# A change to a kernel

A Trainium2 kernel in raw Bass. Each change is traced through the code before it is run; then its result is given, and at the end why.

## The inputs

From the reference program:

~~~python
kernel_name = 'mk_conv_seq_d4_conv_nchw256_r4_bf6723'
~~~

The reference program's inputs, by name, type and shape:

~~~text
x: float32 [16, 64, 32, 32]
L0_conv_w_qkv: float32 [768, 64]
L0_conv_w_proj: float32 [64, 256]
L0_conv_b_proj: float32 [64]
L0_conv_g1: float32 [64]
L0_conv_beta1: float32 [64]
L0_conv_g2: float32 [64]
L0_conv_beta2: float32 [64]
L0_conv_w1: float32 [256, 64]
L0_conv_b1: float32 [256]
L0_conv_w2: float32 [64, 256]
L0_conv_b2: float32 [64]
L1_conv_w1: float32 [64, 64, 3, 3]
L1_conv_g1: float32 [64]
L1_conv_b1: float32 [64]
L1_conv_m1: float32 [64]
L1_conv_v1: float32 [64]
L1_conv_w2: float32 [64, 64, 3, 3]
L1_conv_g2: float32 [64]
L1_conv_b2: float32 [64]
L1_conv_m2: float32 [64]
L1_conv_v2: float32 [64]
L2_conv_weight: float32 [1, 64, 1, 1]
L2_conv_bias: float32 [1, 64, 1, 1]
L3_conv_ln_w: float32 [64]
L3_conv_ln_b: float32 [64]
L3_conv_W_in: float32 [256, 64]
L3_conv_conv_w: float32 [128, 4]
L3_conv_conv_b: float32 [128]
L3_conv_W_x: float32 [36, 128]
L3_conv_W_dt: float32 [128, 4]
L3_conv_b_dt: float32 [128]
L3_conv_A_log: float32 [128, 16]
L3_conv_Dp: float32 [128]
L3_conv_W_out: float32 [64, 128]
~~~

## The kernel

This version passes the check below. Parts that the changes do not touch are left out, as marked.

~~~python
from contextlib import ExitStack
import concourse.bass as bass
from concourse import mybir
ALU = mybir.AluOpType
ACT = mybir.ActivationFunctionType
F32 = mybir.dt.float32
BF16 = mybir.dt.bfloat16
AX_X = mybir.AxisListType.X
P = 128
NB, C, IMG = 16, 64, 32
S = IMG * IMG
HALF = S // 2
# ... lines 13 to 18 left out
GROUPS = HEADS // GH
SCALE = float(DH) ** -0.5
KB = S // P
# ... lines 22 to 24 left out
def layer_norm_phase(nc, sem, x_d, gain, shift, mean_m, out_d):
    with ExitStack() as ctx:
        sb = lambda name, shape, dt=F32: ctx.enter_context(nc.sbuf_tensor(name, shape, dt))
# ... lines 28 to 59 left out
        def _(pe):
            pe.wait_ge(consts_in, 3 * DMA)
            with pe.Fori(0, ROUNDS) as i:
                for u in range(FLIGHT):
                    pe.wait_ge(x_in[u // 2], 2 * (i + 1) * DMA)
                    pe.wait_ge(ln_done, FLIGHT * i + u + 1)
                    for h in range(2):
                        m = nc.tensor.matmul(stats[u][:, h * HALF:(h + 1) * HALF], mm[:], x[:, u, h * HALF:(h + 1) * HALF],
                                             start=True, stop=True)
                    m.then_inc(mean_done, 1)
                for u in range(FLIGHT):
                    pe.wait_ge(sq_done, FLIGHT * i + u + 1)
                    for h in range(2):
                        m = nc.tensor.matmul(stats[u][:, h * HALF:(h + 1) * HALF], mm[:], sq[:, u, h * HALF:(h + 1) * HALF],
# ... lines 74 to 76 left out
        def _(act):
# ... lines 78 to 80 left out
            with act.Fori(0, ROUNDS) as i:
# ... lines 82 to 84 left out
                for u in range(FLIGHT):
# ... lines 86 to 89 left out
                    nc.scalar.activation(rstd[:, u, :], rstd[:, u, :], ACT.Exp, scale=-0.5).then_inc(rstd_done, 1)
        @block.vector
        def _(dve):
            nc.vector.memset(eps[:], EPS).then_inc(eps_set, 1)
            dve.sem_inc(xc_done, FLIGHT)
            dve.sem_inc(xhat_done, FLIGHT)
            dve.wait_ge(consts_in, 3 * DMA)
            with dve.Fori(0, ROUNDS) as i:
                for u in range(FLIGHT):
                    dve.wait_ge(mean_done, FLIGHT * i + u + 1)
                    nc.vector.tensor_tensor(xc[:, u, :], x[:, u, :], stats[u][:], ALU.subtract).then_inc(xc_done, 1)
                for u in range(FLIGHT):
                    dve.wait_ge(rstd_done, FLIGHT * i + u + 1)
                    dve.wait_ge(xn_free, FLIGHT * i + u + 1)
                    nc.vector.tensor_tensor(xn[:, u, :], xc[:, u, :], rstd[:, u, :], ALU.mult).then_inc(xhat_done, 1)
                    dve.wait_ge(xhat_done, FLIGHT * i + u + 1 + FLIGHT)
                    nc.vector.tensor_scalar(xn[:, u, :], xn[:, u, :], gb[:, 0:1], gb[:, 1:2], ALU.mult, ALU.add).then_inc(xn_done, 1)
        @block.gpsimd
        def _(pool):
            pool.sem_inc(xn_free, FLIGHT)
            with pool.Fori(0, ROUNDS) as i:
                for u in range(FLIGHT):
                    pool.wait_ge(xn_done, FLIGHT * i + u + 1)
                    pool.dma_start(ov[bass.ds(FLIGHT * i + u, 1)].rearrange("a p s -> (a p) s"), xn[:, u, :])\
                        .then_inc(stored[u // 2], DMA)
                    if u % 2:
                        pool.wait_ge(stored[u // 2], 2 * (i + 1) * DMA)
                        pool.sem_inc(xn_free, 2)
def attention_phase(nc, sem, xn_d, wqkvT, ident_bf, attn_d):
    NG = NB * GROUPS
    STEPS = 2 * KB
    LATE = 5
    POOL_ADDS = (1, 2, 4, 6, 7)
    ONTO, ADDED, ADDED_BEFORE = 3, 5, 6
    SUMMED = len(POOL_ADDS)
# ... lines 125 to 133 stand in the diff
        ahead = kind in MADE_AHEAD or (kind == "turn" and which == 0) or (kind == "max" and s >= LATE)
        if stage == "lead":
            return ahead
        return not ahead if stage == "last" else True
    def period_units(stage):
        found, at = [], 0
        for s in range(STEPS):
            plan = [("max", h) for h in (0, 1)] + extra.get(s, []) + [("max", h) for h in (2, 3)]
            for kind, which in plan:
                if executed(stage, kind, which, s):
                    found.append((s, kind, which, at % SLOTS))
                at += 1
        return found
    UNITS = {stage: period_units(stage) for stage in ("lead", "first", "mid", "last")}
    N_MAX = {stage: sum(u[1] == "max" for u in us) for stage, us in UNITS.items()}
    N_EXTRA = {stage: len(us) - N_MAX[stage] for stage, us in UNITS.items()}
    def stage_before(stage, grp):
        if stage == "first":
            return "lead"
        return "first" if isinstance(grp, int) and grp == 1 else "mid"
    def counted_before(n, grp):
        if isinstance(grp, int) and grp <= 0:
            return n["lead"] * (grp + 1)
        return n["lead"] + n["first"] + n["mid"] * (grp - 1)
    def unit_count(stage, grp, unit):
        is_max = unit[1] == "max"
        same = [u for u in UNITS[stage] if (u[1] == "max") == is_max]
        return counted_before(N_MAX if is_max else N_EXTRA, grp) + same.index(unit) + 1
    def unit_of(stage, kind, which, s=None):
        return next(u for u in UNITS[stage] if u[1:3] == (kind, which) and s in (None, u[0]))
    def same_bank_before(stage, grp, unit):
        at = UNITS[stage].index(unit)
        for u in reversed(UNITS[stage][:at]):
            if u[3] == unit[3]:
                return stage, grp, u
        if stage == "lead":
            return None
        was = stage_before(stage, grp)
        return was, grp - 1, [u for u in UNITS[was] if u[3] == unit[3]][-1]
    with ExitStack() as ctx:
        sb = lambda name, shape, dt=F32: ctx.enter_context(nc.sbuf_tensor(name, shape, dt))
        ps = lambda name, shape: ctx.enter_context(nc.psum_tensor(name, shape, F32))
        xn = sb("at_xn", [P, S])
        w = sb("at_w", [P, 3 * INNER])
        ident = sb("at_ident", [P, P], BF16)
        ones = sb("at_ones", [P, P])
        ones_bf = sb("at_ones_bf", [P, P], BF16)
        QT = sb("at_QT", [P, 2, S])
        KT = sb("at_KT", [P, 2, S])
        QH = sb("at_QH", [P, 2, S], BF16)
        KH = sb("at_KH", [P, 2, S], BF16)
        V = sb("at_V", [P, 2, KB, P])
        probs = sb("at_probs", [P, KB, GH, HALF])
        prob_sums = sb("at_prob_sums", [P, 2, GH, HALF])
        pmax = sb("at_pmax", [P, KB, GH, 2])
# ... lines 189 to 195 stand in the diff
        O = ps("at_O", [P, HALF])
        names = ("consts_in", "consts_set", "xn_in", "max_ready", "max_done", "extra_ready", "extra_done", "cast_done",
                 "negm_done", "sc_ready", "exp_done", "pv_done", "pool_sums", "raw_done", "den_ready", "add_ready", "block_added", "lden_done",
                 "rden_done", "v_ready", "v_done", "od_free")
        (consts_in, consts_set, xn_in, max_ready, max_done, extra_ready, extra_done, cast_done, negm_done, sc_ready,
         exp_done, pv_done, pool_sums, raw_done, den_ready, add_ready, block_added, lden_done, rden_done,
         v_ready, v_done, od_free) = (sem(f"at_{n}") for n in names)
        att_stored = [sem(f"at_att_stored{n}") for n in range(2)]
        block = ctx.enter_context(nc.Block())
        def hs(h):
            return slice(h * HALF, (h + 1) * HALF)
        def blk(k):
            return slice(k * P, (k + 1) * P)
        def head(h):
            return slice(h * DH, (h + 1) * DH)
        CASTS = (("q", 0), ("k", 0), ("k", 1), ("q", 1))
        def casts(grp, kind, which):
            return 4 * (grp + 1) + CASTS.index((kind, which)) + 1
        def v_halves(grp, half):
            return 2 * (grp + 1) + half + 1
        def image_loop(eng, period):
            period(0, 0, "first")
            period(1, 1, "mid")
            with eng.Fori(0, 2) as i:
                for g in range((NB // 2 - 1) * GROUPS):
                    period((NB // 2 - 1) * GROUPS * i + GROUPS + g, g % GROUPS, "mid")
            period(NG - 2, 0, "mid")
            period(NG - 1, 1, "last")
        @block.sync
        def _(sp):
            for rows in (slice(0, C), slice(C, P)):
                sp.dma_start(w[rows, :], wqkvT).then_inc(consts_in, DMA)
            sp.dma_start(ident[:], ident_bf).then_inc(consts_in, DMA)
            def load_x(b):
                for rows in (slice(0, C), slice(C, P)):
                    sp.dma_start(xn[rows, :], xn_d[bass.ds(b, 1)].rearrange("a c s -> (a c) s")).then_inc(xn_in, DMA)
            def store(b, g, half):
                sp.wait_ge(od_free, 2 * (GROUPS * b + g) + half + 1)
                sp.dma_start(attn_d[bass.ds(b, 1), g * P:(g + 1) * P, hs(half)].rearrange("a c s -> (a c) s"),
                             att[:, half, :]).then_inc(att_stored[half], DMA)
            def image(b, stage):
                if stage != "first":
                    store(b - 1, 1, 1)
                if stage != "last":
                    at = "first" if stage == "first" else "mid"
                    sp.wait_ge(extra_ready, unit_count(at, GROUPS * b, unit_of(at, "q", 1)))
                    sp.wait_ge(v_ready, v_halves(GROUPS * b, 1))
                    load_x(b + 1)
                store(b, 0, 0)
                store(b, 0, 1)
                store(b, 1, 0)
            load_x(0)
            image(0, "first")
            with sp.Fori(0, 2) as i:
                for n in range(NB // 2 - 1):
                    image((NB // 2 - 1) * i + 1 + n, "mid")
            image(NB - 1, "last")
            store(NB - 1, 1, 1)
            for half in range(2):
                sp.wait_ge(att_stored[half], NG * DMA)
        @block.tensor
        def _(pe):
            pe.wait_ge(consts_in, 3 * DMA)
            pe.wait_ge(consts_set, 3)
            def wait_for_bank(stage, grp, unit):
# ... lines 261 to 266 stand in the diff
                    return
                p = par if later == 0 else 1 - par
                for kind, which, at in (("k", 0, 0), ("k", 1, 1), ("q", 1, KB)):
                    if quad == at and heads[0] == 0:
                        pe.wait_ge(cast_done, casts(grp + later - 1, kind, which))
                for h in heads:
                    unit = unit_of(stage, "max", h, s)
                    wait_for_bank(stage, grp, unit)
                    nc.tensor.matmul(ring[:, unit[3], :], QH[head(h), p, blk(quad // 2)], KH[head(h), p, hs(quad % 2)],
                                     start=True, stop=True).then_inc(max_ready, 1)
            def project(stage, grp, par, kind, half):
                if not executed(stage, kind, half, 0):
                    return
                if (kind, half) == ("q", 0) and par == 1:
                    pe.wait_ge(xn_in, (grp + 3) * DMA)
                unit = unit_of(stage, kind, half)
                wait_for_bank(stage, grp, unit)
                n = "qk".index(kind)
                rows = slice(n * C, (n + 1) * C)
                at = n * INNER + (1 - par) * P
                nc.tensor.matmul(ring[:, unit[3], :], w[rows, at:at + P], xn[rows, hs(half)],
                                 start=True, stop=True).then_inc(extra_ready, 1)
            def values_projected(stage, grp, par, half):
                if stage == "last":
                    return
                if stage == "lead" or (stage == "first" and half == 0):
# ... lines 293 to 299 stand in the diff
                    k = half * KB // 2 + n
                    m = nc.tensor.matmul(O[:, blk(n)], xn[rows, blk(k)], w[rows, at:at + P], start=True, stop=True)
                m.then_inc(v_ready, 1)
            def turn(stage, grp, half):
                if not executed(stage, "turn", half, 0):
                    return
                unit = unit_of(stage, "turn", half)
                wait_for_bank(stage, grp, unit)
                pe.wait_ge(negm_done, 2 * (grp + 1 - half) + half + 1)
                for k in range(KB // 2):
                    m = nc.tensor.matmul(ring[:, unit[3], blk(k)], negm[:, half * KB // 2 + k, :, :].rearrange("p h d -> p (h d)"),
                                         ident[:], start=True, stop=True)
                m.then_inc(extra_ready, 1)
            def denominator(src, start, stop):
# ... lines 314 to 321 stand in the diff
                pe.wait_ge(pool_sums, SUMMED * (of_half + 1))
                denominator(prob_sums[:, half, :, :], False, True).then_inc(den_ready, 1)
            def scores(stage, grp, par, s):
                half, kb = divmod(s, KB)
                for h in range(GH):
                    if h % 2 == 0 and not (stage == "first" and s == 0):
                        pe.wait_ge(exp_done, 2 * (STEPS * grp + s - 1) + h // 2 + 1)
                    nc.tensor.matmul(sc[:, h, :], KT[head(h), par, blk(kb)], QT[head(h), par, hs(half)], start=True, stop=False)
                    if kb == 0 and h == 1:
                        at = stage if half else stage_before(stage, grp)
                        pe.wait_ge(extra_done, unit_count(at, grp if half else grp - 1, unit_of(at, "turn", half)))
                    if h % 2:
                        for of in (h - 1, h):
                            row = slice(of * DH, of * DH + 1)
                            m = nc.tensor.matmul(sc[:, of, :], ones_bf[row, :], nrow[row, half, :], start=False, stop=True)
# ... lines 337 to 346 stand in the diff
                    m = nc.tensor.matmul(O[head(h), :], V[:, par, kb, head(h)], probs[:, kb, h, :],
                                         start=(kb == 0), stop=(kb == KB - 1))
                m.then_inc(pv_done, 1)
            def half_before(grp, par, half):
                return (grp, par, 0) if half else (grp - 1, 1 - par, 1)
            def period(grp, par, stage):
                for s in range(STEPS):
                    half, kb = divmod(s, KB)
                    closes = stage != "lead" and not (stage == "first" and half == 0)
                    was_grp, was_par, was_half = half_before(grp, par, half)
# ... lines 357 to 368 stand in the diff
                                values(stage, grp, par, half, k)
                            elif closes:
                                values(stage, was_grp, was_par, was_half, k)
# ... lines 372 to 383 stand in the diff
            image_loop(pe, period)
        @block.scalar
        def _(act):
            nc.scalar.preload_act_table_set("natural_log_exp_and_others")
            def take(stage, grp, unit, to):
                act.wait_ge(extra_ready, unit_count(stage, grp, unit))
                nc.scalar.activation(to, ring[:, unit[3], :], ACT.Copy).then_inc(extra_done, 1)
            def take_raw(grp, half):
                act.wait_ge(pv_done, STEPS * grp + KB * (half + 1))
                if not (isinstance(grp, int) and grp == 0):
                    act.wait_ge(att_stored[half], grp * DMA)
                nc.scalar.activation(att[:, half, :], O[:], ACT.Copy).then_inc(raw_done, 1)
            def reciprocal(of_half):
                act.wait_ge(den_ready, of_half + 1)
                first = isinstance(of_half, int) and of_half == 0
                if not first:
# ... lines 400 to 408 stand in the diff
                                     ACT.Copy).then_inc(v_done, 1)
            def period(grp, par, stage):
                for s in range(STEPS):
                    half, kb = divmod(s, KB)
                    closes = stage != "lead" and not (stage == "first" and half == 0)
                    if stage != "lead":
                        if not (stage == "first" and half == 0):
                            act.wait_ge(pv_done, STEPS * grp + s - KB + 1)
                            if kb == 0 or kb in POOL_ADDS:
                                act.wait_ge(pool_sums, SUMMED * (2 * grp + half - 1) + POOL_ADDS.index(max(kb, 1)) + 1)
                            if kb == ONTO:
                                act.wait_ge(lden_done, 2 * grp + half)
                            if kb == ADDED:
                                act.wait_ge(block_added, DMA * (2 * grp + half))
                        for pair in range(2):
                            act.wait_ge(sc_ready, 2 * (STEPS * grp + s) + pair + 1)
                            two = slice(2 * pair, 2 * pair + 2)
                            nc.scalar.activation(probs[:, kb, two, :].rearrange("p h q -> p (h q)"),
                                                 sc[:, two, :].rearrange("p h q -> p (h q)"), ACT.Exp,
# ... lines 428 to 437 stand in the diff
                        unit = unit_of(stage, kind, which)
                        if kind == "turn":
                            take(stage, grp, unit, nrow[:, which, :])
                        else:
                            take(stage, grp, unit, {"q": QT, "k": KT}[kind][:, 1 - par, hs(which)])
                if stage == "last":
                    take_raw(grp, 1)
                    reciprocal(2 * NG - 1)
            period(-1, 1, "lead")
            image_loop(act, period)
        @block.vector
        def _(dve):
            nc.vector.memset(ones[:], 1.0).then_inc(consts_set, 1)
            nc.vector.memset(ones_bf[:], 1.0).then_inc(consts_set, 1)
            nc.vector.memset(negm[:], 0.0).then_inc(consts_set, 1)
            dve.wait_ge(consts_set, 3)
            def reduce(stage, grp, s, heads):
                if not executed(stage, "max", heads[0], s):
                    return
                _, quad = max_quad(s)
                for h in heads:
                    unit = unit_of(stage, "max", h, s)
                    dve.wait_ge(max_ready, unit_count(stage, grp, unit))
                    nc.vector.tensor_reduce(pmax[:, quad // 2, h, quad % 2:quad % 2 + 1], ring[:, unit[3], :], AX_X, ALU.max,
                                            negate=True).then_inc(max_done, 1)
            def combine(stage, grp, s, half):
                if not executed(stage, "turn", half, s):
                    return
                dve.wait_ge(max_done, unit_count(stage, grp, unit_of(stage, "max", 3, s)))
                four = slice(half * KB // 2, (half + 1) * KB // 2)
                nc.vector.tensor_reduce(negm[:, four, :, 0], pmax[:, four, :, :], AX_X, ALU.min).then_inc(negm_done, 1)
# ... lines 469 to 492 stand in the diff
                        combine(stage, grp, s, 0)
                if stage == "last":
                    normalise(grp, 1)
            period(-1, 1, "lead")
            image_loop(dve, period)
        @block.gpsimd
        def _(pool):
            def period(grp, par, stage):
                for half in range(2):
                    for n, k in enumerate(POOL_ADDS):
                        if k == ADDED_BEFORE:
                            pool.wait_ge(exp_done, 2 * (STEPS * grp + KB * half + ADDED) + 2)
                            pool.wait_ge(pv_done, STEPS * grp + KB * half + ONTO + 1)
                            if not (isinstance(grp, int) and grp == 0 and half == 0):
                                pool.wait_ge(block_added, DMA * (2 * grp + half))
                            pool.sem_inc(add_ready, 1)
                            pool.dma_start(probs[:, ONTO, :, :], probs[:, ADDED, :, :], accum_op=ALU.add).then_inc(block_added, DMA)
                        pool.wait_ge(exp_done, 2 * (STEPS * grp + KB * half + k) + 2)
                        if n:
                            pool.wait_ge(pool_sums, SUMMED * (2 * grp + half) + n)
                        before = probs[:, 0, :, :] if n == 0 else prob_sums[:, half, :, :]
                        nc.gpsimd.tensor_tensor(prob_sums[:, half, :, :], before, probs[:, k, :, :], ALU.add).then_inc(pool_sums, 1)
            image_loop(pool, period)
def feed_forward_conv_phase(nc, sem, attn_d, x_d, wpT, b_proj, g2, beta2, w1T, b1, w2T, b2, mean_m,
                            c1, bn1, c2, bn2, out_d, total):
    ROUNDS = PAIRS // 2
    FF = w1T.shape[1]
    M = FF // P
    PADDED = IMG + 2
    KH = 3
    with ExitStack() as ctx:
        sb = lambda name, shape, dt=F32: ctx.enter_context(nc.sbuf_tensor(name, shape, dt))
# ... lines 525 to 528 left out
        cw = sb("fc_cw", [P, 2, 2 * KH, C])
# ... lines 530 to 534 left out
        att = sb("fc_att", [P, 2, 2, GROUPS, S])
# ... lines 536 to 565 left out
        def hs(h):
            return slice(h * HALF, (h + 1) * HALF)
        def first(t, u, b):
# ... lines 569 to 584 left out
        def _(sp):
            sp.dma_start(wp[:], wpT.rearrange("(g p) c -> p g c", p=P)).then_inc(first_in, DMA)
            sp.dma_start(mm[:], mean_m).then_inc(first_in, DMA)
            def load(i, u):
                sp.wait_ge(y_done, 2 * i + u + 1)
                sp.wait_ge(proj_done, 2 * i + u + 1)
                for b in range(2):
                    for g in range(GROUPS):
                        sp.dma_start(att[:, u, b, g, :], av[bass.ds(2 * i + u, 1), b, g].rearrange("a q s -> (a q) s"))\
# ... lines 594 to 599 left out
            for n, c in enumerate((c1, c2)):
                taps = c.rearrange("i (y x) o -> i y x o", y=KH)
                for x_tap, to in enumerate((cw[0:C, n, 0:KH, :], cw[C:P, n, 0:KH, :], cw[0:C, n, KH:, :])):
                    sp.dma_start(to, taps[:, :, x_tap, :]).then_inc(consts_in, DMA)
# ... lines 604 to 608 left out
        def _(pe):
            pe.sem_inc(proj_done, 2)
            pe.wait_ge(first_in, 2 * DMA)
            def statistics(dst, src, u, done):
                for h in range(2):
                    m = nc.tensor.matmul(dst[u][:, hs(h)], mm[:], src[:, u, hs(h)], start=True, stop=True)
                m.then_inc(done, 1)
            def conv(dst, src, n, u, h):
                for t in range(2 * KH):
                    y0, x0 = h * IMG // 2 + t % KH, 2 * (t // KH)
                    for b in range(2):
                        m = nc.tensor.matmul(dst[u][rows(b), hs(h)], cw[:, n, t, :],
                                             src[:, u, b, y0:y0 + IMG // 2, x0:x0 + IMG],
                                             start=(t == 0), stop=(t == 2 * KH - 1))
                return m
            def project(i, u):
                pe.wait_ge(in_sem[u], (i + 1) * (2 * GROUPS + 1) * DMA)
                pe.wait_ge(c1_done, 4 * i + 2 * u + 2)
                for h in range(2):
                    for g in range(GROUPS):
                        for b in range(2):
                            m = nc.tensor.matmul(A[u][rows(b), hs(h)], wp[:, g, :], att[:, u, b, g, hs(h)],
                                                 start=(g == 0), stop=(g == GROUPS - 1))
                m.then_inc(proj_done, 1)
# ... lines 633 to 638 left out
            def hidden(i, u):
                pe.wait_ge(yn_done, 2 * i + u + 1)
                for t in range(2 * M):
# ... lines 642 to 644 left out
                    for h in range(2):
                        m = nc.tensor.matmul(dst[u][:, hs(h)], w1[:, t // M, (t % M) * P:(t % M + 1) * P], yn[:, u, hs(h)],
                                             start=True, stop=True)
                    m.then_inc(ff1_done, 1)
            def second_layer(i, u):
                pe.wait_ge(relu_done, (2 * i + u + 1) * 2 * M)
                for h in range(2):
                    for m in range(M):
                        for b in range(2):
                            k = nc.tensor.matmul(B[u][rows(b), hs(h)], w2[:, m, :], hid[:, u, b, m, hs(h)],
                                                 start=(m == 0), stop=(m == M - 1))
                k.then_inc(ff2_done, 1)
            def a_pass(back, front):
                i, u = back
                if front:
                    project(*front)
# ... lines 661 to 675 left out
            for stage in (project, means, variances):
# ... lines 677 to 683 left out
        def _(act):
# ... lines 685 to 687 left out
            for n in range(2):
                nc.scalar.activation(bn[:, 4 * n:4 * n + 1], cols[:, 4 * n + 7:4 * n + 8], ACT.Ln, bias=eps[:]).then_inc(bn_ln, 1)
                act.wait_ge(bn_ln, n + 1)
                nc.scalar.activation(bn[:, 4 * n + 1:4 * n + 2], bn[:, 4 * n:4 * n + 1], ACT.Exp, scale=-0.5).then_inc(bn_inv, 1)
# ... lines 692 to 696 left out
            def deviations_and_hidden(i, u):
# ... lines 698 to 700 left out
                nc.scalar.activation(rstd[:, u, :], rstd[:, u, :], ACT.Exp, scale=-0.5).then_inc(rstd_done, 1)
# ... lines 702 to 705 left out
            def pad(i, u):
                act.wait_ge(y2_done, 2 * i + u + 1)
                for b in range(2):
                    m = nc.scalar.activation(first(pad1, u, b), img(y2[rows(b), u, :]), ACT.Copy)
                m.then_inc(pad1_first, 1)
            def relu_conv1(i, u, h):
                act.wait_ge(conv1_done, 4 * i + 2 * u + h + 1)
                for b in range(2):
                    m = nc.scalar.activation(first(pad2, u, b)[:, lines(h), :], img(A[u][rows(b), :])[:, lines(h), :],
                                             ACT.Relu, bias=bn[rows(b), 2:3], scale=bn[rows(b), 1:2])
# ... lines 716 to 735 left out
        def _(dve):
# ... lines 737 to 740 left out
            for n in range(2):
                nc.vector.memset(cw[C:P, n, KH:, :], 0.0).then_inc(cleared, 1)
            nc.vector.memset(total[:], 0.0).then_inc(total_done, 2)
            for n in range(2):
                dve.wait_ge(bn_inv, n + 1)
                k = 4 * n
                nc.vector.tensor_tensor(bn[:, k + 1:k + 2], bn[:, k + 1:k + 2], cols[:, k + 4:k + 5], ALU.mult).then_inc(bn_tmp, 1)
                dve.wait_ge(bn_tmp, 2 * n + 1)
                nc.vector.tensor_tensor(bn[:, k + 3:k + 4], bn[:, k + 1:k + 2], cols[:, k + 6:k + 7], ALU.mult).then_inc(bn_tmp, 1)
# ... lines 750 to 760 left out
            def scale(i, u):
                dve.wait_ge(rstd_done, 2 * i + u + 1)
                nc.vector.tensor_tensor(yn[:, u, :], yc[:, u, :], rstd[:, u, :], ALU.mult).then_inc(xhat_done, 1)
                dve.wait_ge(xhat_done, 2 * i + u + 1)
                nc.vector.tensor_scalar(yn[:, u, :], yn[:, u, :], cols[:, 1:2], cols[:, 2:3], ALU.mult, ALU.add)\
# ... lines 766 to 774 left out
            def copy_conv1(i, u, h):
                dve.wait_ge(c1_done, 4 * i + 2 * u + h + 5)
                for b in range(2):
                    m = nc.vector.tensor_copy(second(pad2, u, b)[:, lines(h), :], first(pad2, u, b)[:, lines(h), :])
                m.then_inc(pad2_second, 1)
            def a_pass(back, front):
# ... lines 781 to 787 left out
                if front:
                    scale(*front)
                dve.wait_ge(conv2_done, 2 * i + u + 1)
                nc.vector.scalar_tensor_tensor(out=res[:, u, :], in0=B[u][:], scalar=bn[:, 5:6],
                                               in1=y2[:, u, :], op0=ALU.mult, op1=ALU.add).then_inc(res_done, 1)
# ... lines 793 to 797 left out
            for stage in (add_x, centre, scale, add_y):
# ... lines 799 to 815 left out
def whitening_phase(nc, sem, x_d, total, pair_m, mask_m, ident_m, centred, wm):
    NC, ITERATIONS = 16, 5
    ROUNDS = PAIRS // 2
    with ExitStack() as ctx:
        sb = lambda name, shape, dt=F32: ctx.enter_context(nc.sbuf_tensor(name, shape, dt))
# ... lines 821 to 884 left out
        def _(act):
# ... lines 886 to 899 left out
            nc.scalar.activation(col[:, 3:4], col[:, 2:3], ACT.Exp, scale=0.5).then_inc(act_step, 1)
        @block.vector
        def _(dve):
            nc.vector.memset(gram[:], 0.0).then_inc(gram_done, 2)
            dve.wait_ge(mean_sum, 1)
            nc.vector.tensor_scalar(mean[:], small[:, 0:1], 1.0 / (NB * S), None, ALU.mult).then_inc(mean_done, 1)
# ... lines 906 to 918 left out
            nc.vector.tensor_tensor(gram[:], gram[:], mask[:], ALU.mult).then_inc(dve_step, 1)
# ... lines 920 to 922 left out
            nc.vector.scalar_tensor_tensor(out=sigma[:], in0=small[:], scalar=1.0 / (NB * S), in1=mask[:],
                                           op0=ALU.mult, op1=ALU.mult).then_inc(dve_step, 1)
            dve.wait_ge(dve_step, 3)
            nc.vector.scalar_tensor_tensor(out=sigma[:], in0=ident[:], scalar=EPS, in1=sigma[:],
                                           op0=ALU.mult, op1=ALU.add).then_inc(dve_step, 1)
            dve.wait_ge(dve_step, 4)
            nc.vector.tensor_tensor(diag[:], sigma[:], ident[:], ALU.mult).then_inc(dve_step, 1)
# ... lines 930 to 934 left out
            nc.vector.tensor_scalar(sn[:], sigma[:], col[:, 1:2], None, ALU.mult).then_inc(dve_step, 1)
            nc.vector.tensor_copy(pw[0][:], ident[:]).then_inc(dve_step, 1)
            for n in range(ITERATIONS):
# ... lines 938 to 941 left out
                nc.vector.tensor_scalar(half_q[:], small[:], 0.5, None, ALU.mult).then_inc(dve_step, 1)
                dve.wait_ge(dve_step, 12 + 4 * n)
                nc.vector.scalar_tensor_tensor(out=pw[0][:], in0=pw[0][:], scalar=1.5, in1=half_q[:],
                                               op0=ALU.mult, op1=ALU.subtract).then_inc(dve_step, 1)
            dve.wait_ge(dve_step, 9 + 4 * ITERATIONS)
            dve.wait_ge(act_step, 2)
            nc.vector.tensor_scalar(wm[:], pw[0][:], col[:, 3:4], None, ALU.mult).then_inc(dve_step, 1)
            dve.wait_ge(dve_step, 10 + 4 * ITERATIONS)
def whiten_norm_phase(nc, sem, x, wm, weight, bias, ln_w, ln_b, mean_m, xw_d, xn_d):
    ROUNDS = PAIRS // FLIGHT
    with ExitStack() as ctx:
        sb = lambda name, shape, dt=F32: ctx.enter_context(nc.sbuf_tensor(name, shape, dt))
# ... lines 954 to 961 left out
        bank = [ctx.enter_context(nc.psum_tensor(f"wn_bank{u}", [P, S], F32)) for u in range(FLIGHT)]
# ... lines 963 to 979 left out
        def _(pe):
            pe.wait_ge(consts_in, 5 * DMA)
            with pe.Fori(0, ROUNDS) as i:
                for n, (src, done) in enumerate(((x, white_done), (xw, mean_done), (sq, var_done))):
                    for u in range(FLIGHT):
# ... lines 985 to 991 left out
                        for h in range(2):
                            hs = slice(h * HALF, (h + 1) * HALF)
                            m = nc.tensor.matmul(bank[u][:, hs], (wm if n == 0 else mm)[:], moving[:, hs], start=True, stop=True)
                        m.then_inc(done, 1)
        @block.scalar
        def _(act):
# ... lines 998 to 1000 left out
            with act.Fori(0, ROUNDS) as i:
# ... lines 1002 to 1004 left out
                for u in range(FLIGHT):
# ... lines 1006 to 1008 left out
                    nc.scalar.activation(rstd[:, u, :], rstd[:, u, :], ACT.Exp, scale=-0.5).then_inc(rstd_done, 1)
        @block.vector
        def _(dve):
            nc.vector.memset(eps[:], EPS).then_inc(eps_set, 1)
            dve.wait_ge(consts_in, 5 * DMA)
            with dve.Fori(0, ROUNDS) as i:
                for u in range(FLIGHT):
                    dve.wait_ge(white_done, FLIGHT * i + u + 1)
                    dve.wait_ge(free, FLIGHT * i + u + 1)
                    nc.vector.tensor_scalar(xw[:, u, :], bank[u][:], cols[:, 0:1], cols[:, 1:2], ALU.mult, ALU.add)\
# ... lines 1019 to 1022 left out
                for u in range(FLIGHT):
                    dve.wait_ge(rstd_done, FLIGHT * i + u + 1)
                    nc.vector.tensor_tensor(xn[:, u, :], xc[:, u, :], rstd[:, u, :], ALU.mult).then_inc(xhat_done, 1)
                    dve.wait_ge(xhat_done, FLIGHT * i + u + 1)
                    nc.vector.tensor_scalar(xn[:, u, :], xn[:, u, :], cols[:, 2:3], cols[:, 3:4], ALU.mult, ALU.add)\
# ... lines 1028 to 1040 left out
def state_space_phase(nc, sem, xn_d, xw_d, w_inT, conv_w, conv_b, w_xT, w_dtT, b_dt, a_log, d_p, w_outT,
# ... lines 1042 to 1050 left out
    with ExitStack() as ctx:
        sb = lambda name, shape, dt=F32: ctx.enter_context(nc.sbuf_tensor(name, shape, dt))
        ps = lambda name: ctx.enter_context(nc.psum_tensor(name, [P, S], F32))
# ... lines 1054 to 1097 left out
        def hs(h):
            return slice(h * HALF, (h + 1) * HALF)
        TURN = 3
# ... lines 1101 to 1170 left out
        def _(pe):
# ... lines 1172 to 1180 left out
            def unit(b, par, k):
                if k == 0:
# ... lines 1183 to 1186 left out
                    for h in range(2):
                        for k in range(KC // 2):
                            m = nc.tensor.matmul(aux[:, hs(h)], w_taps[:, k, :], xn[:, h * HALF + 2 * k:(h + 1) * HALF + 2 * k],
                                                 start=(k == 0), stop=(k == KC // 2 - 1))
                elif k == 1:
                    pe.wait_ge(pre_done, b + 1)
                    for h in range(2):
                        m = nc.tensor.matmul(aux[:, hs(h)], w_in[0:C, DI:2 * DI], xn[0:C, KC - 1 + h * HALF:KC - 1 + (h + 1) * HALF],
                                             start=True, stop=True)
                elif k == 2:
                    pe.wait_ge(gate_done, b + 1)
                    pe.wait_ge(u_done, b + 1)
                    for h in range(2):
                        m = nc.tensor.matmul(aux[0:2 * N + R, hs(h)], w_x[:], u_in[:, par, hs(h)], start=True, stop=True)
                else:
# ... lines 1202 to 1204 left out
                    for h in range(2):
                        m = nc.tensor.matmul(aux[:, hs(h)], w_dt[rows, :], dt[rows, hs(h)], start=True, stop=True)
                m.then_inc(aux_ready, 1)
            pe.sem_inc(y_ready, DEPTH)
            def spread(dst, first, b, par, n):
                for h in range(2):
                    m = nc.tensor.matmul(dst[:, hs(h)], select[:, first + n, :], bc[0:3 * 2 * N, par, hs(h)],
                                         start=True, stop=True)
                return m
            def add_state(b, par, n):
                pe.wait_ge(seen_done, b * N + n + 2)
                if n == 0:
                    pe.wait_ge(y_step, b + 1)
                    for h in range(2):
                        nc.tensor.matmul(Y[:, hs(h)], diag[:, KC, :], u_in[:, par, hs(h)], start=True, stop=False)
                for h in range(2):
                    m = nc.tensor.matmul(Y[:, hs(h)], ident[:], seen[:, n % DEPTH, hs(h)], start=False, stop=(n == N - 1))
                m.then_inc(y_ready, 1)
            def step(b, par, n):
# ... lines 1224 to 1227 left out
                for at, k in ((AT_X, 0), (AT_Z, 1), (AT_BC, 2), (AT_DT, 3)):
                    if n == at:
                        unit(b + 1, 1 - par, k)
            for k in range(4):
                unit(0, 0, k)
# ... lines 1233 to 1236 left out
            with pe.Fori(0, NB // 2) as j:
                for g in range(2):
                    b = 2 * j + g
                    before = (b, g, TURN - 1)
                    for now in loop_steps(b, g):
                        step(*now)
                        add_state(*before)
                        before = now
                        if now[2] == 1:
# ... lines 1246 to 1248 left out
                            for h in range(2):
                                nc.tensor.matmul(aux[0:C, hs(h)], w_out[:], yv[:, hs(h)], start=True, stop=False)
                                m = nc.tensor.matmul(aux[0:C, hs(h)], ident[0:C, 0:C], xw[:, g, hs(h)], start=False, stop=True)
                            m.then_inc(out_ready, 1)
        @block.scalar
        def _(act):
# ... lines 1255 to 1275 left out
            def softplus(b):
# ... lines 1277 to 1282 left out
                nc.scalar.activation(soft[0][:], soft[0][:], ACT.Exp, scale=-1.0).then_inc(exp_done, 1)
# ... lines 1284 to 1295 left out
            nc.scalar.activation(a_neg[:], a_neg[:], ACT.Exp).then_inc(a_exp, 1)
# ... lines 1297 to 1306 left out
            def make_decay(b, par, n):
                if n == 0:
                    act.wait_ge(delta_done, b + 1)
                for h in range(2):
# ... lines 1311 to 1315 left out
                    nc.scalar.activation(decay[:, hs(h)], delta[:, par, hs(h)], ACT.Exp, scale=a_neg[:, n:n + 1])\
# ... lines 1317 to 1341 left out
        def _(dve):
# ... lines 1343 to 1348 left out
            for k in range(KC + 1):
                nc.vector.tensor_scalar(diag[:, k, :], ident[:], cw[:, k:k + 1] if k < KC else cols[:, 2:3], None, ALU.mult)\
# ... lines 1351 to 1355 left out
            nc.vector.tensor_scalar(a_neg[:], a_neg[:], -1.0, None, ALU.mult).then_inc(a_set, 1)
            take_rest(0, 0)
            def scan(b, par, n):
# ... lines 1359 to 1361 left out
                nc.vector.tensor_tensor_scan(now[:, hs(0)], decay[:, hs(0)], drive[:, n % DEPTH, hs(0)], 0.0,
                                             ALU.mult, ALU.add).then_inc(first_half_done, 1)
                dve.wait_ge(first_half_done, b * N + n + 1)
                dve.wait_ge(decay_done, 2 * (b * N + n) + 2)
                nc.vector.tensor_tensor_scan(now[:, hs(1)], decay[:, hs(1)], drive[:, n % DEPTH, hs(1)], now[:, HALF - 1:HALF],
                                             ALU.mult, ALU.add).then_inc(state_done, 1)
            def see(b, par, n):
# ... lines 1369 to 1371 left out
                nc.vector.tensor_tensor(seen[:, n % DEPTH, :], state[:, n % 2, :], Cp[:], ALU.mult).then_inc(seen_done, 1)
            def finish(b, par, n):
                if n == 0:
                    dve.wait_ge(y_ready, (b + 1) * N + DEPTH)
                    nc.vector.tensor_tensor(yv[:], gate[:, par, :], Y[:], ALU.mult).then_inc(y_step, 1)
# ... lines 1377 to 1393 left out
        def _(pool):
            pool.sem_inc(drive_done, DEPTH)
            def make_drive(b, par, n):
# ... lines 1397 to 1400 left out
                nc.gpsimd.tensor_tensor(drive[:, n % DEPTH, :], du[:, par, :], bsb[:, n % SLOTS, :], ALU.mult).then_inc(drive_done, 1)
# ... lines 1402 to 1405 left out
            def make_du(b, par):
# ... lines 1407 to 1411 left out
                nc.gpsimd.tensor_tensor(du[:, par, :], delta[:, par, :], u_in[:, par, :], ALU.mult).then_inc(du_done, 1)
# ... lines 1413 to 1430 left out
def conv_transformer_ssm(nc, a, out):
    with ExitStack() as ctx:
        def sem(name):
            return ctx.enter_context(nc.semaphore(name))
        def scratch(name, shape):
            return nc.dram_tensor(name, shape, F32, kind="Internal").ap()
# ... lines 1437 to 1458 left out
def kernel(**inputs):
# ... lines 1460 to 1480 left out
    for name, v in arrays.items():
        v = np.ascontiguousarray(v)
        sent[f"in_{name}"] = v
        args[name] = nc.dram_tensor(f"in_{name}", v.shape, mybir.dt.from_np(v.dtype), kind="ExternalInput").ap()
    out = nc.dram_tensor("out", (NB, C, IMG, IMG), F32, kind="ExternalOutput").ap()
# ... lines 1486 to 1488 left out
~~~

## The check

Each version is built for the chip and then run in the instruction-level simulator with its race detector on. The run must end, and the outputs must be finite and agree with the reference within bounds. A version can fail by a data race, a semaphore race, a deadlock, NaN or inf, wrong values, a read of memory that it has not written, or a refusal by the build. The simulator fills memory that was never written with NaN and refuses most reads of bytes that still belong to an earlier tile.

## Change 1, to the kernel above

~~~diff
--- before.py
+++ after.py
@@ -125,9 +125,9 @@
     SLOTS = 3
     extra = {0: [("q", 0)], 1: [("k", 0)], 3: [("k", 1)], 7: [("turn", 1)], 9: [("q", 1)], 15: [("turn", 0)]}
     MADE_AHEAD = ("q", "k")
-    ADDED_AT, SUMS_AT, V_AT = 2, 2, 3
+    V_AT, SUMS_AT = 1, 2
     LAST_KB = KB - 1
-    PV_AT = {0: (LAST_KB,), 4: (0, 1), 5: (2, 3), 6: (4, 5), 7: (6,)}
+    PV_AT = {0: (LAST_KB,), 3: (0,), 4: (1, 2), 5: (3, 4), 6: (5,), 7: (6,)}
     def max_quad(s):
         return (0, STEPS - LATE + s) if s < LATE else (1, s - LATE)
     def executed(stage, kind, which, s):
@@ -189,7 +189,6 @@
         negm = sb("at_negm", [P, KB, GH, DH], BF16)
         nrow = sb("at_nrow", [P, 2, HALF], BF16)
         lden = sb("at_lden", [P, HALF])
-        rden = sb("at_rden", [P, HALF])
         att = sb("at_att", [P, 2, HALF])
         sc = ps("at_sc", [P, GH, HALF])
         ring = ps("at_ring", [P, SLOTS, HALF])
@@ -261,6 +260,8 @@
                 before = same_bank_before(stage, grp, unit)
                 if before:
                     pe.wait_ge(max_done if before[2][1] == "max" else extra_done, unit_count(*before))
+                    if before[2][1] in "qk":
+                        pe.wait_ge(cast_done, casts(before[1], *before[2][1:3]))
             def maxima(stage, grp, par, s, heads):
                 later, quad = max_quad(s)
                 if not executed(stage, "max", heads[0], s):
@@ -293,7 +294,7 @@
                     if v_halves(grp, half) > 1:
                         pe.wait_ge(v_done, v_halves(grp, half) - 1)
                 else:
-                    pe.wait_ge(lden_done, 2 * grp + half)
+                    pe.wait_ge(raw_done, 2 * grp + half)
                 at = 2 * INNER + (1 - par) * P
                 rows = slice(half * C, (half + 1) * C)
                 for n in range(KB // 2):
@@ -314,8 +315,11 @@
                 for h in range(GH):
                     m = nc.tensor.matmul(O[head(h), :], ones[:, head(h)], src[:, h, :], start=start, stop=stop)
                 return m
-            def denominators_added(of_half):
-                pe.wait_ge(raw_done, of_half + 1)
+            def denominators_added(of_half, v_count):
+                if v_count is None:
+                    pe.wait_ge(raw_done, of_half + 1)
+                else:
+                    pe.wait_ge(v_done, v_count)
                 pe.wait_ge(block_added, DMA * (of_half + 1))
                 denominator(probs[:, ONTO, :, :], True, False)
             def denominators_sums(of_half, half):
@@ -337,10 +341,10 @@
                         m.then_inc(sc_ready, 1)
             def values(stage, grp, par, half, kb):
                 if kb == 0:
-                    if stage == "last":
-                        pe.wait_ge(lden_done, 2 * grp + half)
+                    if stage == "first" and half == 0:
+                        pe.wait_ge(v_done, v_halves(grp, half))
                     else:
-                        pe.wait_ge(v_done, v_halves(grp, half))
+                        pe.wait_ge(od_free, 2 * grp + half)
                 if kb == KB - 1:
                     pe.wait_ge(exp_done, 2 * (STEPS * grp + KB * half + kb) + 2)
                 for h in range(GH):
@@ -357,12 +361,14 @@
                     if stage != "lead":
                         scores(stage, grp, par, s)
                     maxima(stage, grp, par, s, (0, 1))
-                    if closes and kb == ADDED_AT:
-                        denominators_added(2 * grp + half - 1)
-                    if closes and kb == SUMS_AT:
-                        denominators_sums(2 * grp + half - 1, was_half)
                     if kb == V_AT:
                         values_projected(stage, grp, par, half)
+                    if closes and kb == SUMS_AT:
+                        denominators_added(2 * grp + half - 1, None if stage == "last" else v_halves(grp, half))
+                        denominators_sums(2 * grp + half - 1, was_half)
+                    for kind, which in extra.get(s, []):
+                        if kind != "turn":
+                            project(stage, grp, par, kind, which)
                     if stage != "lead":
                         for k in PV_AT.get(kb, ()):
                             if kb:
@@ -372,12 +378,10 @@
                     for kind, which in extra.get(s, []):
                         if kind == "turn":
                             turn(stage, grp, which)
-                        else:
-                            project(stage, grp, par, kind, which)
                     maxima(stage, grp, par, s, (2, 3))
                 if stage == "last":
                     values(stage, grp, par, 1, KB - 1)
-                    denominators_added(2 * NG - 1)
+                    denominators_added(2 * NG - 1, None)
                     denominators_sums(2 * NG - 1, 1)
             pe.wait_ge(xn_in, 2 * DMA)
             period(-1, 1, "lead")
@@ -400,9 +404,7 @@
                     act.wait_ge(rden_done, of_half)
                 nc.scalar.activation(lden[:], O[:], ACT.Ln).then_inc(lden_done, 1)
                 act.wait_ge(lden_done, of_half + 1)
-                if not first:
-                    act.wait_ge(od_free, of_half)
-                nc.scalar.activation(rden[:], lden[:], ACT.Exp, scale=-1.0).then_inc(rden_done, 1)
+                nc.scalar.activation(O[:], lden[:], ACT.Exp, scale=-1.0).then_inc(rden_done, 1)
             def take_v(grp, par, half):
                 act.wait_ge(v_ready, v_halves(grp, half))
                 nc.scalar.activation(V[:, 1 - par, half * KB // 2:(half + 1) * KB // 2, :].rearrange("p k d -> p (k d)"), O[:],
@@ -428,10 +430,10 @@
                                                  scale=SCALE).then_inc(exp_done, 1)
                     if closes and kb == 0:
                         take_raw(grp if half else grp - 1, 1 - half)
+                    if stage != "last" and kb == V_AT:
+                        take_v(grp, par, half)
                     if closes and kb == SUMS_AT:
                         reciprocal(2 * grp + half - 1)
-                    if stage != "last" and kb == V_AT:
-                        take_v(grp, par, half)
                     for kind, which in extra.get(s, []):
                         if not executed(stage, kind, which, s):
                             continue
@@ -469,24 +471,25 @@
             def cast(stage, grp, par, kind, which):
                 if not executed(stage, kind, which, which):
                     return
-                of, to = {"q": (QT, QH), "k": (KT, KH)}[kind]
-                dve.wait_ge(extra_done, unit_count(stage, grp, unit_of(stage, kind, which)))
-                nc.vector.tensor_copy(to[:, 1 - par, hs(which)], of[:, 1 - par, hs(which)]).then_inc(cast_done, 1)
+                to = {"q": QH, "k": KH}[kind]
+                unit = unit_of(stage, kind, which)
+                dve.wait_ge(extra_ready, unit_count(stage, grp, unit))
+                nc.vector.tensor_copy(to[:, 1 - par, hs(which)], ring[:, unit[3], :]).then_inc(cast_done, 1)
             def normalise(grp, half):
                 dve.wait_ge(raw_done, 2 * grp + half + 1)
                 dve.wait_ge(rden_done, 2 * grp + half + 1)
-                nc.vector.tensor_tensor(att[:, half, :], att[:, half, :], rden[:], ALU.mult).then_inc(od_free, 1)
+                nc.vector.tensor_tensor(att[:, half, :], att[:, half, :], O[:], ALU.mult).then_inc(od_free, 1)
             def period(grp, par, stage):
                 for s in range(STEPS):
+                    if s == SUMS_AT + 1 and stage not in ("lead", "first"):
+                        normalise(grp - 1, 1)
+                    if s == KB + SUMS_AT + 1 and stage != "lead":
+                        normalise(grp, 0)
                     reduce(stage, grp, s, (0, 1))
-                    if s == 3 and stage not in ("lead", "first"):
-                        normalise(grp - 1, 1)
-                    if s == KB + 3 and stage != "lead":
-                        normalise(grp, 0)
-                    reduce(stage, grp, s, (2, 3))
                     for kind, which in extra.get(s, []):
                         if kind in MADE_AHEAD:
                             cast(stage, grp, par, kind, which)
+                    reduce(stage, grp, s, (2, 3))
                     if s == LATE - 1:
                         combine(stage, grp, s, 1)
                     if s == LATE + KB - 1:
~~~

### Trace

1. Diff inventory, in order.
- Constants: `ADDED_AT` goes; `V_AT` 3→1, `SUMS_AT` 2; `PV_AT` moves k=0 to step 3, (1,2) to 4, (3,4) to 5, 5 to 6.
- SBUF `rden` is removed.
- `wait_for_bank` gains a `cast_done` wait after a q/k unit.
- `values_projected` waits `raw_done`, not `lden_done`.
- `denominators_added` waits `v_done` or `raw_done`.
- `values` waits `od_free` (first half: `v_done`).
- PE order per step: V projection, denominators, q/k projection, PV, turn, maxima 2-3.
- ACT: the reciprocal Exp writes bank `O`, its `od_free` wait goes, and `take_v` precedes `reciprocal`.
- DVE: the cast reads `ring` on `extra_ready`; `normalise` reads `O` and moves before the reduces.

2. Names. `rden` had two printed uses, the Exp output and the `normalise` input; both now name `O`. `ADDED_AT` has no printed use left. The space shrinks. PSUM holds 4 (`sc`) + 3 (`ring`) + 1 (`O`) = 8 banks, as before.

3. Operands. ACT writes fp32 `O`, a 4-byte PSUM write, which is legal. `normalise` has `att` in SBUF and `O` in PSUM: one PSUM tensor input, legal. The cast reads fp32 PSUM and writes bf16 SBUF, legal.

4. Bank `O`, middle period, grp=2, half=0. Step 0: PV k=7 of (1,1), bringing `pv_done` to 32. `take_raw(1,1)` waits 16·1+16=32, giving `raw_done` 4. Step 1: PE waits `raw_done` ≥ 4 and projects V; ACT copies it, `v_done`=2·3+0+1=7. Step 2: PE waits `v_done` ≥ 7, then writes the denominators (of_half=3), `den_ready` 4. ACT Ln, `lden_done` 4, Exp into `O`, `rden_done` 4. DVE multiplies, `od_free` 4. Step 3: PV k=0 waits `od_free` ≥ 2·2+0=4. Each access is ordered by the count before it.

5. Bank `O`, ends. Lead: V halves count 1 and 2; the second waits for 1. First, half 0: the projection waits 2, `v_done` becomes 3, and PV k=0 waits 3. First, half 1: `raw_done` ≥ 1, V count 4, denominators of_half 0, `od_free` 1, PV waits 1. Last: no V projection; `denominators_added(2*grp+half-1, None)` waits `raw_done` ≥ 2·grp+half. The tail waits `raw_done` ≥ 2·NG, posted by the closing `take_raw(grp, 1)`. The PE tail issues k=7 first, so no cycle.

6. Is `V` still ordered once `values` drops its `v_done` wait? PV of grp reads `V[:, par]`, filled in grp-1, whose last count is 2·grp+2. The denominators in grp-1's half 1 waited exactly v_halves(grp-1,1)=2·grp+2, also for the last group. In "first", the wait for 3 covers the lead's 2. Overwriting `V[:, 1-par]` at step 1 follows `take_raw`, which waited for the previous group's k=7.

7. Does the removed `od_free` wait in `reciprocal` expose the previous multiply? That DVE read of `O` precedes `od_free`, which PV k=0 waited for, and that PV precedes the next `pv_done`, raw copy and denominators. `lden` is rewritten only after `rden_done`.

8. PV against the exponentials. PV k=6 at step 7 follows `scores(7)`, whose h=2 wait covers step 6. Step 4 takes 1 and 2, step 5 takes 3 and 4, all older. k=7 keeps its own wait. The accumulating DMA onto `probs[:, ONTO]` still waits `pv_done` for k=3 and `exp_done` for k=5. ACT's rewrite of block 3 waits `lden_done` 2·grp+half, posted at step 2.

9. Ring counts. The q/k cast order is q0, k0, k1, q1 at steps 0, 1, 3, 9, matching `CASTS`; lead counts are 1 to 4 and later ones 4·(grp+1)+1 onwards. A unit is `(s, kind, which, slot)`, so `before[2][1:3]` is (kind, which). `"max" in "qk"` and `"turn" in "qk"` are false. Period positions: q0 at 2 (slot 2), next used by max 0 of step 1; k0 at 7 (slot 1), next used at 10; k1 at 16, next 19; q1 at 42, next 45. Both readers' counts precede each reuse.

10. Can the new waits close a cycle? At step 3 DVE blocks in `normalise` until `rden_done`, which needs PE's step 2 denominators and ACT's step 2 reciprocal. PE step 2 needs banks reduced in steps 1 and 2, which DVE did before, plus `v_done` from ACT step 1. ACT step 2 issues both exponentials first, so PE's scores of step 3 can go. PV k=0 then needs only `normalise`, placed ahead of DVE's step 3 reduces. At step 0, `project` q0 waits `xn_in` (grp+3)·16; for grp=1 that is 64, the loads of images 0 and 1. Load 1 needs only V half 1 and q1 at step 9 of group 0. `take_raw` needs stores whose multiplies ended a group earlier. No cycle.

11. `QH`/`KH` overwrite: the cast at step 0 fills index 1-par, last read by maxima at step 4 of grp-1, finished long before `extra_ready` of the new unit. `xn` reload waits both `v_ready` half 1 and `extra_ready` q1, which cover all PE reads.

12. Two readers of one ring bank: ACT does `act.wait_ge(extra_ready, ...)` and copies `ring[:, unit[3], :]`; DVE waits the same count and copies the same bank. Nothing orders the pair. Is it a conflict? Neither writes there, so the bytes cannot differ by order. The Trainium skill's PSUM page, however, says ACT and DVE reads of one bank and quadrant collide on silicon, reads against reads included. Whether the simulator's detector counts two reads is not shown by any printed line. This stays open as the one exposure.

13. Weighing. The counts for `O`, `V`, `probs`, `lden` and the ring reuse all close on printed waits, and no cycle is found. The values keep the same arithmetic, since the cast rounds the same fp32 that ACT copies. The riskiest new access is DVE's read of `ring` beside ACT's. Its reuse is closed by `pe.wait_ge(cast_done, casts(before[1], *before[2][1:3]))`; the read-read overlap has no ordering line. A detector of conflicting accesses needs a write in the pair, so a pass is the likelier forecast, with a bank conflict the main alternative.

Verdict before the run: it passes the check (chance of passing: 66 in 100).

### Result

The version failed with a data race.

~~~text
PsumBankConflict: PSUM bank conflict (core 0): Activation READ(at_ring) and the earlier DVE READ(at_ring) both use PSUM bank 6, partitions 0-31, and nothing orders them: the earlier instruction is DVE instruction #29 and engine Activation is only synchronized with DVE instructions through #28.
Prior Instruction I-17621 : DVE TensorCopy wait:S[at_extra_ready]>=1 out=[dt.bfloat16@at_QH_set:[[2048, 128], [1, 512]]] in=[dt.float32@at_ring_set+1024:[[1536, 128], [1, 512]]]  update:S[at_cast_done]++1
Current Instruction I-12567 : ACT Activation wait:S[at_extra_ready]>=1 out=[dt.float32@at_QT_set:[[2048, 128], [1, 512]]] in=[dt.float32@at_ring_set+1024:[[1536, 128], [1, 512]], 0, 1, 0] func=ActivationFunctionType.Copy  update:S[at_extra_done]++1
~~~

## Trying a fix

Step 12 found this: Activation's copy into `at_QT_set` and DVE #29's cast both start on `at_extra_ready` >= 1 and read `at_ring`, bank 6. Waiting in `cast` for `extra_done` orders every q/k pair and keeps the direct ring read.

~~~diff
--- before.py
+++ after.py
@@ -474,5 +474,5 @@
                 to = {"q": QH, "k": KH}[kind]
                 unit = unit_of(stage, kind, which)
-                dve.wait_ge(extra_ready, unit_count(stage, grp, unit))
+                dve.wait_ge(extra_done, unit_count(stage, grp, unit))
                 nc.vector.tensor_copy(to[:, 1 - par, hs(which)], ring[:, unit[3], :]).then_inc(cast_done, 1)
             def normalise(grp, half):
~~~

`extra_done` has the same numbering as `extra_ready`, so the cast follows ACT's copy, and `cast_done` still guards the bank's reuse. At steps 0, 1, 3 and 9 ACT reaches its copy without needing that cast or a later reduce, so no cycle appears. The space is unchanged. What remains is a fault in the new handling of `O` that this early conflict hid; its counts close on the printed lines, so a pass is likely. Chance of passing: 87 in 100.

The patched version passed the check.

The run confirms that ordering the ring's two readers is enough for the check to pass; the patched version was not run on a chip. The patch cures the fault. It gives up the overlap of ACT's copy with DVE's cast, and the cast no longer starts on `extra_ready`. A wait in `take` on `cast_done` for the q and k units would order the pair too. The forecast's hidden fault in `O` did not appear.

## Why change 1 failed

The Trainium skill's PSUM page gives the rule: two engines that access one bank and quadrant at the same time collide, reads against reads included. It reports error 1004 and mostly wrong data for colliding readers, so a run on a chip could go wrong too wherever the two reads overlap (this kernel: not run there).

The kernel before the change was protected twice: `cast` waited `extra_done`, ACT's own increment, and read `QT` or `KT` in SBUF, not the ring.

The trace in hindsight. Step 12 found the exact pair and cited the page that condemns it, then left it open. Step 13 overrode it: "A detector of conflicting accesses needs a write in the pair". That is false: a bank conflict concerns accesses by two engines to one bank and quadrant that nothing orders, whatever the direction, and the run reported this one as a data race.

Step 12's "Neither writes there, so the bytes cannot differ by order" is also beside the point, since ScalarE and VectorE reads that overlap can themselves return wrong data.

Step 9 tested only reuse of the slot by the next PE write ("Both readers' counts precede each reuse"), not the two readers against each other. Its positions 2, 7, 16 and 42 and slot 2 for q0 recount correctly. The printed `extra_ready` waits in `take` and `cast` were enough to decide the case.

To carry over. When a change puts two engines on one PSUM bank and quadrant, even if both only read, check that a wait or a chain of waits orders the two accesses against each other; a shared producer count and waits before the bank's reuse do not order them.
